# A change to a kernel

A Trainium2 kernel in raw Bass. Each change is traced through the code before it is run; then its result is given, and at the end why.

## The inputs

From the reference program:

~~~python
kernel_name = 'mk_decoder_preln_d2_seqx_r4_d52c7d'
~~~

The reference program's inputs, by name, type and shape:

~~~text
x: float32 [2, 1024, 256]
ctx_1024: float32 [2, 64, 256]
L0_attn_Wq: float32 [256, 1024]
L0_attn_Wkv: float32 [256, 2048]
L0_attn_Wo: float32 [1024, 256]
L0_attn_bo: float32 [256]
L0_attn_rel_emb: float32 [32, 16]
L0_xattn_Wq: float32 [256, 512]
L0_xattn_Wk: float32 [256, 512]
L0_xattn_Wv: float32 [256, 512]
L0_xattn_Wo: float32 [512, 256]
L0_xattn_bo: float32 [256]
L0_ffn_norm_weight: float32 [256]
L0_ffn_gate_weight: bfloat16 [8, 256]
L0_ffn_gate_bias: bfloat16 [8]
L0_ffn_mlp1_weight: bfloat16 [8, 512, 256]
L0_ffn_mlp1_bias: bfloat16 [8, 512]
L0_ffn_mlp2_weight: bfloat16 [8, 256, 256]
L0_ffn_mlp2_bias: bfloat16 [8, 256]
L1_attn_la_wqs: float32 [16, 256, 64]
L1_attn_la_wks: float32 [16, 256, 64]
L1_attn_la_wvs: float32 [16, 256, 64]
L1_attn_la_pw: float32 [1024, 256]
L1_attn_la_pb: float32 [256]
L1_attn_la_g: float32 [256]
L1_attn_la_b: float32 [256]
L1_attn_lf_w1: float32 [256, 1024]
L1_attn_lf_b1: float32 [1024]
L1_attn_lf_w2: float32 [1024, 256]
L1_attn_lf_b2: float32 [256]
L1_attn_lf_g: float32 [256]
L1_attn_lf_b: float32 [256]
L1_attn_sa_wqs: float32 [16, 256, 64]
L1_attn_sa_wks: float32 [16, 256, 64]
L1_attn_sa_wvs: float32 [16, 256, 64]
L1_attn_sa_pw: float32 [1024, 256]
L1_attn_sa_pb: float32 [256]
L1_attn_sa_g: float32 [256]
L1_attn_sa_b: float32 [256]
L1_attn_pf_w1: float32 [256, 1024]
L1_attn_pf_b1: float32 [1024]
L1_attn_pf_w2: float32 [1024, 256]
L1_attn_pf_b2: float32 [256]
L1_attn_pf_g: float32 [256]
L1_attn_pf_b: float32 [256]
L1_xattn_W_qa: float32 [8, 256, 256]
L1_xattn_b_qa: float32 [8, 256]
L1_xattn_W_ka: float32 [8, 256, 256]
L1_xattn_b_ka: float32 [8, 256]
L1_xattn_W_va: float32 [8, 256, 256]
L1_xattn_b_va: float32 [8, 256]
L1_xattn_W_qt: float32 [8, 256, 256]
L1_xattn_b_qt: float32 [8, 256]
L1_xattn_W_kt: float32 [8, 256, 256]
L1_xattn_b_kt: float32 [8, 256]
L1_xattn_W_vt: float32 [8, 256, 256]
L1_xattn_b_vt: float32 [8, 256]
L1_xattn_W_o: float32 [8, 256, 256]
L1_xattn_b_o: float32 [8, 256]
L1_xattn_W_ffn: float32 [8, 256, 256]
L1_xattn_b_ffn: float32 [8, 256]
L1_xattn_gamma: float32 [8, 256]
L1_xattn_beta: float32 [8, 256]
L1_xattn_gating_factor: float32 [8]
L1_ffn_Wg: float32 [256, 8]
L1_ffn_A: float32 [8, 256, 16]
L1_ffn_B: float32 [8, 16, 256]
~~~

## The kernel

This version passes the check below. Parts that the changes do not touch are left out, as marked.

~~~python
import math
from contextlib import ExitStack
import numpy as np
import concourse.bass as bass
from concourse import mybir
F32 = mybir.dt.float32
F32R = mybir.dt.float32r
BF16 = mybir.dt.bfloat16
ALU = mybir.AluOpType
ACT = mybir.ActivationFunctionType
AX = mybir.AxisListType
P = 128
D = 256
KC = D // P
B, T = 2, 1024
N = B * T
CH = 512
# ... lines 18 to 20 left out
CP = PT * P
NP = N // CP
BP = T // CP
EPS = 1e-5
H0, DH = 16, 64
HP = H0 // 2
NKEY = 64
XH, WIN = 8, 4
WK = NKEY // WIN
E0, I0 = 8, 256
LIMIT, ALPHA = 7.0, 1.702
SEG = 32
FF = 1024
EH, EHD = 8, 32
# ... lines 35 to 38 left out
FILL = 16
ROUTED = E0 * N + (E0 - 1) * CP
FILLS = -(-ROUTED // P // FILL)
class Signals:
    def __init__(self, nc, phase):
        self.nc, self.phase, self.made, self.ctx = nc, phase, {}, ExitStack()
    def __call__(self, name):
        if name not in self.made:
            self.made[name] = self.ctx.enter_context(self.nc.semaphore(f"{self.phase}_{name}"))
# ... lines 48 to 56 left out
class Banks:
    def __init__(self, sig, banks, units):
        self.sig, self.banks, self.units = sig, banks, units
        self.at = {u: i for i, u in enumerate(units)}
    def __call__(self, stage, n):
        return self.banks[self.at[stage, n] % len(self.banks)]
    def take(self, pe, stage, n):
        i = self.at[stage, n]
        if i >= len(self.banks):
            holder, m = self.units[i - len(self.banks)]
            pe.wait_ge(self.sig(f"{holder}_out"), m + 1)
        return self(stage, n)
class Turns:
    def __init__(self, psum):
        self.psum, self.count, self.unit, self.holder, self.taken = psum, 0, {}, {}, {}
    def add(self, sig, units, banks):
        for stage, n in units:
            bank = min(banks, key=lambda b: self.taken.get(b, -1))
            self.unit[sig.phase, stage, n] = bank, self.holder.get(bank)
            self.holder[bank] = sig, stage, n
            self.taken[bank] = self.count
            self.count += 1
    def of(self, sig):
        return TurnsOf(self, sig)
class TurnsOf:
    def __init__(self, turns, sig):
        self.turns, self.sig = turns, sig
    def __call__(self, stage, n):
        return self.turns.psum[:, self.turns.unit[self.sig.phase, stage, n][0], :]
    def take(self, pe, stage, n):
        held = self.turns.unit[self.sig.phase, stage, n][1]
        if held:
            sig, holder, m = held
            pe.wait_ge(sig(f"{holder}_out"), m + 1)
        return self(stage, n)
# ... lines 92 to 102 left out
def norm_buffers(sb, name, tiles=PT):
# ... lines 104 to 106 left out
    tiles = st.shape[1]
# ... lines 108 to 117 left out
    tiles = rs.shape[1]
# ... lines 119 to 134 left out
def part_columns(pe, sig, banks, stage, n, rows, ident, dt=F32):
    bank = banks.take(pe, stage, n)
    if dt != F32:
        bank = bank.bitcast(dt)
    for k in range(KC):
        for t in range(PT):
            last = pe.transpose(bank[:, (k * PT + t) * P:(k * PT + t + 1) * P], rows[:, t, k * P:(k + 1) * P], ident[:, :])
    last.then_inc(sig(f"{stage}_ps"), 1)
def part_projected(pe, sig, banks, stage, s, weight, cols, count):
    for u in range(count // 2):
        bank = banks.take(pe, stage, s * (count // 2) + u)
# ... lines 146 to 151 left out
def part_rows(pe, sig, banks, stage, n, cols, weight, pieces, width=D):
    bank = banks.take(pe, stage, n)
# ... lines 154 to 160 left out
def split_projected(pe, sig, banks, stage, s, weight, cols, count, parts=None):
    terms = passes(KC)
    for u in parts or range(count // 2):
        bank = banks.take(pe, stage, s * (count // 2) + u)
# ... lines 165 to 170 left out
def split_rows(pe, sig, banks, stage, n, cols, weight, pieces):
    terms = passes(pieces)
    bank = banks.take(pe, stage, n)
# ... lines 174 to 178 left out
def prepare(nc, A, S, K, psum, hT, raw, W):
    ident, identb, mhalf = K["ident"], K["identb"], K["mhalf"]
    with ExitStack() as ctx:
        sig = Signals(nc, "s")
# ... lines 183 to 187 left out
        ctxT, pe_, hc = sb("ctxT", [P, KC, P]), sb("pe", [P, KC, NKEY]), sb("hc", [P, KC, P])
# ... lines 189 to 197 left out
        ek = sb("ek", [P, B, 2, KC, 4 * NKEY])
        ev = sb("ev", [P, B, D])
# ... lines 200 to 205 left out
        with nc.Block() as block:
            @block.sync
            def _(sp):
# ... lines 209 to 213 left out
                sp.dma_start(S["ek"].rearrange("b p n -> p b n"),
                             ek[:, :, :, :, :].rearrange("p b s m k -> p b (s m k)")).then_inc(sig("st"), 16)
                sp.wait_ge(sig("ev_out"), 1)
                sp.dma_start(S["ev"].rearrange("b p n -> p b n"), ev[:, :, :]).then_inc(sig("st"), 16)
# ... lines 218 to 224 left out
            def _(g):
# ... lines 226 to 233 left out
                for b in range(B):
                    g.tensor_tensor(hc[:, :, b * NKEY:(b + 1) * NKEY], ctxT[:, :, b * NKEY:(b + 1) * NKEY],
# ... lines 236 to 238 left out
                g.memset(ek[:, :, :, :, :], 0.0).then_inc(sig("zeroed"), 1)
                rstd(3)
            @block.scalar
            def _(a):
# ... lines 243 to 262 left out
                for hd in range(2):
                    for hp in range(4):
                        keys = psum[hd * DH:(hd + 1) * DH, 4, hp * P:(hp + 1) * P].rearrange("p (w k) -> p w k", k=WK)
                        last = a.activation(kb[hd * DH:(hd + 1) * DH, :, hp, hd * WK:(hd + 1) * WK], keys, ACT.Copy)
# ... lines 267 to 281 left out
            def _(pe):
# ... lines 283 to 307 left out
                for s in range(2):
                    for b in range(B):
                        for k in range(KC):
                            last = pe.matmul(psum[s * NKEY:(s + 1) * NKEY, 0, b * D:(b + 1) * D],
                                             ctxT[:, k, b * NKEY:(b + 1) * NKEY], wev[:, s, k, :],
# ... lines 313 to 349 left out
            def _(v):
# ... lines 351 to 361 left out
                for hd in range(2):
                    for hp in range(4):
                        vals = psum[hd * DH:(hd + 1) * DH, 5, hp * P:(hp + 1) * P].rearrange("p (w k) -> p w k", k=WK)
                        last = v.tensor_copy(vb[hd * DH:(hd + 1) * DH, :, hp, hd * WK:(hd + 1) * WK], vals)
# ... lines 366 to 368 left out
                chain(v.tensor_scalar(gate[:, :], gate[:, :], EHD ** -0.5, None, ALU.mult))
                for s in range(2):
                    v.wait_ge(sig("ek_ps"), s + 1)
                    for m in range(KC):
# ... lines 373 to 377 left out
                        chain(v.tensor_scalar(t1[:, i, :], t1[:, i, :], gate[:, 0:1] if s else EHD ** -0.5, None, ALU.mult))
                    for hd in range(4):
                        rows = slice(hd * EHD, (hd + 1) * EHD)
                        for b in range(B):
                            last = v.tensor_copy(ek[rows, b, s, :, hd * NKEY:(hd + 1) * NKEY],
                                                 t1[rows, 2 * s:2 * s + 2, b * NKEY:(b + 1) * NKEY])
                        last.then_inc(sig("ek_out"), 1)
                v.wait_ge(sig("ev_ps"), 1)
                v.tensor_tensor(ev[:, :, :], psum[:, 0, :].rearrange("p (b n) -> p b n", b=B),
# ... lines 387 to 392 left out
                for u, (c, k) in enumerate(units):
                    v.wait_ge(sig("hT_hi"), u + 1)
                    cols = slice(c * CH, (c + 1) * CH)
                    v.tensor_tensor(hT[1][:, k, cols], psum[:, empty[u][0], :], hT[0][:, k, cols].bitcast(F32), ALU.subtract)
        return [sig]
def self_attention(nc, A, S, K, psum, early):
    ident = K["ident"]
    with ExitStack() as ctx:
# ... lines 401 to 408 left out
        KT = T // P
        GQ = 2 * P
        strip = sb("strip", [P, 2, 2, STRIP])
        QH, QL, KH, KL = (sb(n, [P, B, T], F32R, lies) for n, lies in (("QH", 32), ("QL", 32), ("KH", 96), ("KL", 96)))
        V = sb("V", [P, B, KT, P])
# ... lines 414 to 416 left out
        pT = sb("pT", [P, 2, 2, KT, GQ])
        o = sb("o", [P, 2, GQ])
        blocks = [(pair, b) for pair in range(HP) for b in range(B)]
        tiles = [(pair, b, qt) for pair, b in blocks for qt in range(KT)]
        NI, NG = len(tiles), len(tiles) // 2
        parts = [("k", 0), ("k", 1), ("q", 0), ("q", 1)] + [("v", c) for c in range(KT // 2)]
        NU = len(parts)
# ... lines 424 to 430 left out
        def probs(st, j):
            n, hl = st // 2, st % 2
            qt = tiles[n][2]
            return pT[:, n // 2 % 2, hl, 4 * j:4 * j + 4, (qt % 2) * P:(qt % 2 + 1) * P]
        sig = Signals(nc, "a")
# ... lines 436 to 438 left out
        with nc.Block() as block:
            @block.sync
            def _(sp):
# ... lines 442 to 452 left out
                for g in range(NG):
# ... lines 454 to 462 left out
                    if NG // 2 <= g < NG // 2 + FILLS:
                        i = g - NG // 2
                        sp.wait_ge(early["have"]("fill"), 1)
                        rows = slice(i * FILL, min((i + 1) * FILL, ROUTED // P))
                        part = S["xs"].rearrange("(p n) d -> p n d", p=P)[:, rows, :].rearrange("p n d -> p (n d)")
# ... lines 468 to 470 left out
                    if g == NG - 7:
                        sp.wait_ge(sig(f"st{(g - 1) % 2}"), 16 * ((g - 1) // 2 + 1))
                        load_rows(sp, early["have"], 0, early["rows"])
# ... lines 474 to 480 left out
            def _(pe):
                def scores(n):
# ... lines 483 to 487 left out
                    q = slice(qt * P, (qt + 1) * P)
                    for c in range(2):
                        k = slice(c * CH, (c + 1) * CH)
                        for i, (qq, kk) in enumerate(((QH, KH), (QL, KH), (QH, KL))):
                            for hl in range(2):
                                rows = slice(hl * DH, (hl + 1) * DH)
                                last = pe.matmul(scores_banks(hl)[:, c, :], qq[rows, b, q], kk[rows, b, k],
# ... lines 495 to 507 left out
                def values(g, half):
# ... lines 509 to 515 left out
                    for kt in range(half * KT // 2, (half + 1) * KT // 2):
                        for hl in range(2):
                            rows = slice(hl * DH, (hl + 1) * DH)
                            last = pe.matmul(bank_o[rows, 0:GQ], V[:, b, kt, rows], pT[:, g % 2, hl, kt, :],
# ... lines 520 to 522 left out
                def project(u):
# ... lines 524 to 530 left out
                    tok = slice(b * T + c * CH, b * T + (c + 1) * CH)
                    if what in "qk":
                        col = slice(0, P) if what == "q" else slice(P, 2 * P)
                        for i, (ws, hs, k) in enumerate(terms):
                            last = pe.matmul(bank, W[:, ws, k, col], hT[hs][:, k, tok], start=i == 0, stop=i == len(terms) - 1)
                    else:
                        for t in range(2):
                            tile = slice(b * T + (2 * c + t) * P, b * T + (2 * c + t + 1) * P)
# ... lines 539 to 635 left out
            def _(v):
# ... lines 637 to 656 left out
                def project(u):
# ... lines 658 to 660 left out
                    if what == "k":
                        tok = slice(c * CH, (c + 1) * CH)
                        last = v.tensor_tensor(KL[:, b, tok], bank, KH[:, b, tok].bitcast(F32), ALU.subtract)
                    elif what == "q":
                        tok = slice((1 - c) * CH, (2 - c) * CH)
                        last = v.scalar_tensor_tensor(QL[:, b, tok], bank[:, ::-1], -DH ** -0.5, QH[:, b, tok].bitcast(F32),
                                                      ALU.mult, ALU.subtract)
                    else:
                        rows = V[:, b, 2 * c:2 * c + 2, :]
                        last = v.tensor_tensor(rows, rows, bank.rearrange("p (t s n) -> p t s n", t=2, s=2)[:, :, 1, :], ALU.add)
# ... lines 671 to 702 left out
def load_rows(sp, have, s, rows):
    for dst, src in rows:
        sp.dma_start(dst, src).then_inc(have(f"rows{s}"), 16)
# ... lines 706 to 708 left out
def mixture_rows(A, S, slots, s):
    oT, x, wkeys, wvals = slots[s % 2]
    tok = slice(s * CP, (s + 1) * CP)
    return [(oT[:, :, :], S["oT"][:, :, tok].rearrange("h p n -> p h n")),
            (x[:, :, :], A["x"][tok, :].rearrange("(t p) d -> p t d", p=P)),
# ... lines 714 to 726 left out
def mixture_early(nc, ctx, A, S):
# ... lines 728 to 738 left out
    early["rows"] = mixture_rows(A, S, [early["slot"]], 0)
# ... lines 740 to 748 left out
class OneBank:
    def __init__(self, bank):
        self.bank = bank
    def __call__(self, stage, n):
        return self.bank
    def take(self, pe, stage, n):
        return self.bank
CROSSED = (2 * KC * FF + 3 * HP * CP + 2 * H0 * SEG + 2 * PT * D) * 4 + 2 * LINE
def mixture_places(at, made):
# ... lines 758 to 768 left out
    pT = made("pT", [P, CP], F32, at)
    at = max(at + CP * 4, crossed + CROSSED)
    return {"x1": x1, "h": h, "hT": hT, "pr": pr, "pT": pT, "end": at}
def part_scores(pe, sig, banks, s, cols, wkeys):
    bank = banks.take(pe, "bs", s)
# ... lines 774 to 778 left out
def first_mixture_tile(nc, A, K, bank, early, sb, past, projected):
    ident, mhalf = K["ident"], K["mhalf"]
    sig, have = early["sig"], early["have"]
    banks = OneBank(bank)
    at = early["end"]
    where = early["places"] = mixture_places(at, lambda name, shape, dt, at: nc.alloc_sbuf_tensor_at(f"b_{name}", shape, dt, offset=at))
    x1, h, hT, pr, pT = (where[n] for n in ("x1", "h", "hT", "pr", "pT"))
# ... lines 786 to 807 left out
    def scalar(a, k):
# ... lines 809 to 814 left out
        elif k == 5:
            a.wait_ge(sig("bp_ps"), 1)
            a.activation(pT[:, :], bank[:, 0:CP], ACT.Copy).then_inc(sig("bp_out"), 1)
# ... lines 818 to 854 left out
def cross_and_mixture(nc, ctx, A, S, K, psum, early, old):
    ident, identb, mhalf, rev = K["ident"], K["identb"], K["mhalf"], K["rev"]
    sig, have = early["sig"], early["have"]
# ... lines 858 to 874 left out
    h, hT, pr, pT = (places[n] for n in ("h", "hT", "pr", "pT"))
# ... lines 876 to 910 left out
    best, at = sb("best", [P, PT, E0]), sb("at", [P, PT, E0], mybir.dt.uint32)
    place, gap, ratio = sb("place", [P, NP, 2, PT]), sb("gap", [P, PT]), sb("ratio", [P, PT])
# ... lines 913 to 922 left out
    NU = (N * 2 - E0) // CP + E0
    upto, full, limit = sb("upto", [P, E0, E0]), sb("full", [P, E0, E0]), sb("limit", [P, E0])
    turn_i, turn = sb("turn_i", [P, NU], mybir.dt.int32), sb("turn", [P, NU])
    tiles, ends, skipped = sb("tiles", [P, E0]), sb("ends", [P, E0]), sb("skipped", [P, E0])
# ... lines 927 to 931 left out
    def order(r):
        a, b, c = r, r - 1, r - 2
        every = [("ay", a + 1), ("mT", c), ("mg", c), ("bT", a), ("bp", b), ("by", b), ("bs", a), ("mr", c), ("ay_rest", a + 1)]
        if r == 0:
            every = [("ay", 1), ("ay_rest", 1)]
        if r == NP + 1:
            every += [("mc", 0), ("br", 0)]
        return [(stage, s) for stage, s in every if 0 <= s < NP and not (s == 0 and stage in ("bT", "bp", "bs"))]
    every_round = range(NP + 2)
    turns = Turns(psum)
    following = Signals(nc, "g")
    for r in every_round:
        for stage, s in order(r):
            if stage != "ay_rest":
                turns.add(sig, [(stage, s)], range(8))
    ahead = 2
    every_unit = range(-ahead - 1, NU)
    for i in every_unit:
        if i + ahead + 1 < NU:
            turns.add(sig, [("xt", i + ahead + 1)], range(8))
        if 0 <= i + ahead < NU:
            turns.add(sig, [("ug", i + ahead)], range(8))
            turns.add(sig, [("ul", i + ahead)], range(8))
        if i >= 0:
            turns.add(sig, [("m2", i)], range(8))
    turns.add(following, [("dT", 0)] + [("dq", u) for u in range(4)] + [("dk", u) for u in range(4)], range(8))
    banks = turns.of(sig)
    def loaded(eng, s):
        if s < 2:
            eng.wait_ge(have(f"rows{s}"), 16 * 4)
        else:
            eng.wait_ge(sig(f"lx{s % 3}"), 16 * 2 * ((s - 2) // 3 + 1))
    def loaded_context(eng, s):
        if s < 2:
            eng.wait_ge(have(f"rows{s}"), 16 * 4)
# ... lines 967 to 970 left out
    def sync(sp, then):
        def fetch(s):
            tok = slice(s * CP, (s + 1) * CP)
# ... lines 974 to 976 left out
            sp.dma_start(oT[:, :, :], S["oT"][:, :, tok].rearrange("h p n -> p h n")).then_inc(sig(f"lx{s % 3}"), 16)
            sp.dma_start(x[:, :, :], A["x"][tok, :].rearrange("(t p) d -> p t d", p=P)).then_inc(sig(f"lx{s % 3}"), 16)
# ... lines 979 to 983 left out
        def store(s):
            r = s % 2
            rows = then["rows"][:, s, :, :] if s < 2 else x3[:, r, :, :]
            sp.wait_ge(sig("x3"), s + 1)
            sp.dma_start(S["x3"][s * CP:(s + 1) * CP, :].rearrange("(t p) d -> p t d", p=P),
                         rows).then_inc(sig(f"st{r}"), 16)
            grid = S["x3p"].rearrange("(b i s t l) d -> b s l i t d", b=B, i=SEG, s=BP, t=PT)
            for l in range(P // SEG):
                sp.dma_start(grid[s // BP, s % BP, l, :, :, :],
                             rows[l * SEG:(l + 1) * SEG, :, :]).then_inc(sig(f"st{r}"), 16)
# ... lines 994 to 1029 left out
    def tensor(pe, then):
# ... lines 1031 to 1036 left out
        def attention(stage, s):
            if stage == "ay":
                loaded(pe, s)
                pe.wait_ge(have("wo"), 16)
                banks.take(pe, "ay", s)
# ... lines 1042 to 1051 left out
            elif stage == "bp":
                pe.wait_ge(sig("b_probs"), s + 1)
                bank = banks.take(pe, "bp", s)
# ... lines 1055 to 1058 left out
            elif stage == "by":
                loaded_context(pe, s)
                pe.wait_ge(sig("bp_out"), s + 1)
                bank = banks.take(pe, "by", s)
                for t in range(PT):
                    last = pe.matmul(bank[:, t * D:(t + 1) * D], pT[:, t * P:(t + 1) * P], wvals[s % 3][:, :], start=True, stop=True)
                last.then_inc(sig("by_ps"), 1)
        def routing(stage, s):
            if stage == "br":
                pe.wait_ge(sig("made"), 9)
                pe.transpose(banks.take(pe, "br", 0)[0:NB, 0:P], b1l[:, :], ident[:, :]).then_inc(sig("br_ps"), 1)
# ... lines 1070 to 1072 left out
            elif stage == "mg":
                pe.wait_ge(sig("mT_out"), s + 1)
                pe.wait_ge(have("gate"), 16 * 3)
                bank = banks.take(pe, "mg", s)
# ... lines 1077 to 1081 left out
            elif stage == "mr":
# ... lines 1083 to 1086 left out
                bank = banks.take(pe, "mr", s)
# ... lines 1088 to 1095 left out
            elif stage == "mc":
                pe.wait_ge(sig("m_seen"), NP)
                pe.matmul(banks.take(pe, "mc", 0)[:, 0:E0], ones[:, :], seen[:, NP, :], start=True, stop=True).then_inc(sig("mc_ps"), 1)
# ... lines 1099 to 1108 left out
        def up(j):
            e = expert[j]
            pe.wait_ge(sig("xt_out"), j + 1)
            for half, stage in enumerate(("ug", "ul")):
                bank = banks.take(pe, stage, j)
# ... lines 1114 to 1123 left out
        def down(j):
            e = expert[j]
            pe.wait_ge(sig("m_lo"), j + 1)
            bank = banks.take(pe, "m2", j)
# ... lines 1128 to 1152 left out
    def scalar(a, then):
# ... lines 1154 to 1175 left out
        for r in every_round:
# ... lines 1177 to 1196 left out
            if 0 < b < NP:
                a.wait_ge(sig("bp_ps"), b + 1)
                a.wait_ge(sig("by_ps"), b)
                a.activation(pT[:, :], banks("bp", b)[:, 0:CP], ACT.Copy).then_inc(sig("bp_out"), 1)
# ... lines 1201 to 1296 left out
    def vector(v, then):
# ... lines 1298 to 1352 left out
        def two_best(s):
# ... lines 1354 to 1363 left out
            chain(v.tensor_copy(place[:, s, :, :], at[:, :, 0:2].rearrange("p t k -> p k t")))
            if s:
                v.wait_ge(sig("m_spot"), s)
            chain(v.tensor_tensor(chosen[:, :, :], over_tiles(eight[:, :], 2 * PT),
                                  spread(place[:, s, :, :].rearrange("p k t -> p (k t)"), E0), ALU.is_equal))
# ... lines 1369 to 1411 left out
        def refound():
            chain(v.tensor_tensor(moved[:, :], ends[:, :], tiles[:, :], ALU.subtract))
            chain(v.scalar_tensor_tensor(moved[:, :], moved[:, :], float(CP), region[:, :], ALU.mult, ALU.subtract))
            chain(v.tensor_tensor(match[:, :, :], over_tiles(eight[:, :], NP * 2 * PT),
                                  spread(place[:, :, :, :].rearrange("p s k t -> p (s k t)"), E0), ALU.is_equal))
# ... lines 1417 to 1420 left out
        def combined(s):
# ... lines 1422 to 1436 left out
            rows = then["rows"][:, s, :, :] if s < 2 else x3[:, r, :, :]
            v.tensor_tensor(rows, x2[:, s, :, :], mo[:, :, :], ALU.add).then_inc(sig("x3"), 1)
# ... lines 1439 to 1515 left out
    return {"signals": [sig, have], "routed": routed, "rows_stored": rows_stored, "where": where, "following": following, "turns": turns, "sync": sync, "tensor": tensor,
            "scalar": scalar, "gpsimd": gpsimd, "vector": vector}
def group_attentions(nc, A, S, K, psum, before):
# ... lines 1519 to 1524 left out
    sig, have = before["following"], Signals(nc, "gw")
# ... lines 1526 to 1536 left out
        both = over(holder, name, [P, 2, pieces, width], F32R, lies)
# ... lines 1538 to 1541 left out
    qT, kT = over("crossed", "qT", [P, HP, CP]), over("crossed", "kT", [P, HP, CP])
# ... lines 1543 to 1589 left out
    turns = before["turns"]
    turns.add(sig, units, range(8))
    banks = turns.of(sig)
# ... lines 1593 to 1598 left out
        at = s % NP * CP
# ... lines 1600 to 1609 left out
    def load_projections(sp, step):
        if 0 <= step < 2 * PIECES:
            i, part = (WK_, WV)[step // PIECES], step % PIECES
            cols = slice(part % 2 * 512, (part % 2 + 1) * 512)
# ... lines 1614 to 1624 left out
    def sync(sp, then):
        def fetch(s):
            if local(s):
                sp.wait_ge(sig("dl_h"), PT * (s - 1))
            else:
                sp.wait_ge(sig("e_pb"), s - 1)
                sp.wait_ge(sig("dT_ps"), s - 1)
                sp.wait_ge(sig("st"), stores(((s - NP) // BP + 1) * BP))
            dst, rows = rows_in(s)
            sp.dma_start(dst, rows).then_inc(sig(f"ld_{'x' if local(s) else 'e'}{s % 2}"), 16)
# ... lines 1635 to 1645 left out
        def store(s):
            at = s % NP * CP
            sp.wait_ge(sig("result"), s + 1)
            if local(s):
                grid = S["a2p"].rearrange("(b i s t l) d -> b s l i t d", b=B, i=SEG, s=BP, t=PT)
                for l in range(P // SEG):
                    sp.dma_start(grid[s // BP, s % BP, l, :, :, :],
# ... lines 1653 to 1697 left out
    def tensor(pe, then):
        def scores(s, t):
            for par in range(2):
                bank = banks.take(pe, "ds", 4 * s + 2 * t + par)
                half_rows = slice(par * DH, (par + 1) * DH)
                for m in range(HP):
                    for q in range(P // SEG):
                        tok = slice(t * P + q * SEG, t * P + (q + 1) * SEG)
                        last = pe.matmul(bank[q * SEG:(q + 1) * SEG, m * SEG:(m + 1) * SEG],
                                         qT[half_rows, m, tok], kT[half_rows, m, tok], start=True, stop=True)
                last.then_inc(sig("ds_ps"), 1)
        def values(s, t):
            pe.wait_ge(sig("d_turned"), PT * s + t + 1)
            pe.wait_ge(sig("dv_out"), 4 * s + 2 * (t + 1))
            if t == 0:
                for g in range(P // SEG):
                    banks.take(pe, "do", 4 * s + g)
            for m in range(HP):
                for par in range(2):
                    for g in range(P // SEG):
                        part = slice(g * SEG, (g + 1) * SEG)
                        last = pe.matmul(banks("do", 4 * s + g)[par * DH:(par + 1) * DH, (t * HP + m) * SEG:(t * HP + m + 1) * SEG],
                                         val[part, t, (2 * m + par) * DH:(2 * m + par + 1) * DH],
                                         prT[part, t, par * HP + m, :], start=True, stop=True)
                        if t == PT - 1 and m == HP - 1 and par == 1:
                            last.then_inc(sig("do_ps"), 1)
        def own_values(s, t):
            pe.wait_ge(sig("w_lo"), ready(s, WV))
            for n in range(2):
                bank = banks.take(pe, "dv", 4 * s + 2 * t + n)
# ... lines 1728 to 1780 left out
    def scaled_queries(a, s, units):
        for u in units:
# ... lines 1783 to 1785 left out
            a.activation(qT[:, 2 * u:2 * u + 2, :], halves(banks("dq", 4 * s + u)), ACT.Copy,
# ... lines 1787 to 1924 left out
    def keys(v, s, us):
# ... lines 1926 to 1938 left out
    def vector(v, then, combined):
        chain = Chain(v, sig("v_chain"))
        def shifted(s, t):
            if s:
                v.wait_ge(sig("d_turned"), PT * (s - 1) + t + 1)
            for par in range(2):
                n = 4 * s + 2 * t + par
                v.wait_ge(sig("ds_ps"), n + 1)
                sc = banks("ds", n)[:, 0:HP * SEG].rearrange("p (m k) -> p m k", k=SEG)
                heads = slice(par * HP, (par + 1) * HP)
# ... lines 1949 to 1981 left out
        for s in range(NG + 1):
# ... lines 1983 to 2001 left out
            if front and back:
                keys(v, s, (0, 1))
# ... lines 2004 to 2007 left out
            if front and back:
                keys(v, s, (2, 3))
# ... lines 2010 to 2028 left out
                low_columns(v, "dT", s + 1, eT)
            if front:
                inverse(s, 1)
                transposed(s, 0)
            if back:
                low_hidden(s - 1, (0,))
            if not back:
                combined(NP - 3)
            if front:
                transposed(s, 1)
            if not back:
                combined(NP - 2)
            if back:
                low_hidden(s - 1, (1,))
            if back:
                low_hidden(s - 1, (2, 3))
            if s == 1:
                low_part(v, 0, W2)
            if s == NP - 1:
                low_part(v, 1, WK_)
            if s == NP:
                low_part(v, 1, PW)
            if s == NG - 1:
                then["low_parts"](v)
            if front:
                outputs(s, range(4))
            if back and front:
                last_sum(s - 1)
            if not back:
                combined(NP - 1)
            if back and front:
                last_norm(s - 1)
            if s == NG - 1:
                then["first_norm"](v)
        then["steps_vector"](v, last_sum, last_norm)
    return {"rows": x, "load_queries": load_queries, "load_projections": load_projections, "load_output": load_output, "load_rest": load_rest, "first_units": first_units,
            "high_part": lambda a, i: high_part(a, 0, i), "first_columns": lambda a: high_columns(a, 0),
            "first_queries": lambda a, units: scaled_queries(a, 0, units), "root": root,
            "residual": residual, "first_stats": first_sums, "first_norm": first_norm,
            "low_part": lambda v, i: low_part(v, 0, i), "low_columns": lambda v: low_columns(v, "dT", 0, eT),
            "first_keys": lambda v, units: keys(v, 0, units), "free": room["attended"],
            "signals": [sig, have], "sig": sig, "where": where, "turns": turns, "tiles": NG, "sync": sync, "tensor": tensor,
            "scalar": scalar, "gpsimd": gpsimd, "vector": vector}
def context_and_low_rank(nc, A, S, K, psum, out, before, stored):
    ident, mhalf, rev = K["ident"], K["mhalf"], K["rev"]
    sig, have = Signals(nc, "e"), Signals(nc, "ew")
    past, where, NG = before["sig"], dict(before["where"], free=before["free"]), before["tiles"]
    def over(holder, name, shape, dt=F32):
        made = nc.alloc_sbuf_tensor_at(f"e_{name}", shape, dt, offset=where[holder])
        where[holder] += (math.prod(shape[1:]) * 4 + 31) // 32 * 32
        return made
    def sb(name, shape, dt=F32):
        return over("free", name, shape, dt)
    wq, cs = over("wq", "wq", [P, 4, KC, D]), over("wq", "cs", [P, 2, T])
    x = over("wk", "x", [P, NP, PT, D])
    wq2 = over("wv", "wq2", [P, 4, 2, KC, D], F32R)
    hT = over("eT", "hT", [P, 2, KC, CP], F32R)
    qT = over("qT", "qT", [P, 2, 2, KC, CP])
    ek, ev = over("kT", "ek", [P, B, 2, KC, 4 * NKEY]), over("pw", "ev", [P, B, D])
    pr = over("val", "pr", [P, PT, EH, P])
    turned = over("pr", "turned", [P, 2, KC, CP])
    HR = 3
    h = over("e", "h", [P, HR, PT, D])
    pT = over("pw", "pT", [P, EH, CP])
    vec, bias = over("pw", "vec", [P, 4, D]), over("pw", "bias", [P, 2, D], F32R)
    wf = over("w1", "wf", [P, KC, D])
    fw, fb = over("w1", "fw", [P, KC, E0 * R + E0]), over("w1", "fb", [P, 1, D])
    y, f = (over("w1", n, [P, PT, D]) for n in ("y", "f"))
    gT, fT = (over("w1", n, [P, KC, CP]) for n in ("gT", "fT"))
    oT = over("w1", "oT", [P, KC, CP])
    x5, o = over("w2", "x5", [P, 2, PT, D]), over("w2", "o", [P, 2, PT, D])
    wo = over("w2", "wo", [P, KC, D])
    hw, hwT = over("w2", "hw", [P, PT, E0 * R]), over("w2", "hwT", [P, 1, CP])
    bq, gb = sb("bq", [P, 4, KC]), sb("gb", [P, 2, KC])
    even, mean = sb("even", [P, P]), sb("mean", [P, P], F32R)
    HALF = P // 2
    NU = PT * KC
    nmx, total = sb("nmx", [P, NU, 4]), sb("total", [P, NU, 4])
    en, yn, fn = (norm_buffers(sb, n) for n in ("en", "yn", "fn"))
    best, at = sb("best", [P, PT, E0]), sb("at", [P, PT, E0], mybir.dt.uint32)
# ... lines 2109 to 2120 stand in the diff
        return [(stage, p, n) for stage, p, n in every if 0 <= p < NP]
    every_step = range(NP + 2)
    per = {"eq": 4, "es": NU, "ep": NU, "eo": KC}
    turns = before["turns"]
    last = NG - 1
    turns.add(past, [("dy", last)], range(8))
    turns.add(sig, [("eT", 0)] + [("eq", i) for i in range(4)] + [("gb", 0)], range(8))
    turns.add(past, [("fT", last)] + [("f1", 4 * last + i) for i in range(4)], range(8))
    turns.add(sig, [("es", i) for i in range(NU)], range(7))
    turns.add(past, [("fy", last)], range(7))
# ... lines 2131 to 2137 stand in the diff
        sp.wait_ge(past("dq_ps"), 4 * NG)
        sp.dma_start(wq[:, :, :, :], A["e_wq"]).then_inc(have("wq"), 16)
        sp.dma_start(bq[:, :, :], A["e_bq"]).then_inc(have("cs"), 16)
        sp.dma_start(cs[:, :, :], A["e_cs"]).then_inc(have("cs"), 16)
        sp.wait_ge(past("dk_ps"), 4 * NG)
        sp.wait_ge(past("st"), count)
        for s in range(NP - 2):
            load_rows(sp, have, s, rows[s])
        sp.wait_ge(past("ds_ps"), 4 * NG)
        sp.dma_start(ek[:, :, :, :, :].rearrange("p b s m k -> p b (s m k)"), S["ek"].rearrange("b p n -> p b n")).then_inc(have("k"), 16)
    def load_last_but_one(sp, count):
        sp.wait_ge(past("st"), count)
        load_rows(sp, have, NP - 2, rows[NP - 2])
        sp.wait_ge(past("dy_ps"), NG)
        sp.dma_start(vec[:, :, :], A["e_vec"]).then_inc(have("vec"), 16)
        sp.dma_start(ev[:, :, :], S["ev"].rearrange("b p n -> p b n")).then_inc(have("v"), 16)
        sp.wait_ge(past("f1_ps"), 4 * NG)
        sp.dma_start(wf[:, :, :], A["e_wf"]).then_inc(have("wf"), 16)
        sp.dma_start(fw[:, :, :], A["f_w"]).then_inc(have("f"), 16)
        sp.dma_start(fb[:, 0, :], A["f_b"]).then_inc(have("f"), 16)
        sp.wait_ge(past("fy_ps"), NG)
        sp.dma_start(wo[:, :, :], A["e_wo"]).then_inc(have("wo"), 16)
    def load_last(sp, count):
        sp.wait_ge(past("st"), count)
        load_rows(sp, have, NP - 1, rows[NP - 1])
    def sync(sp):
        grid = out.rearrange("b (j s t l) d -> b s l j t d", j=SEG, s=BP, t=PT)
        for s in range(NP):
            sp.wait_ge(sig("fo_out"), s + 1)
            for l in range(P // SEG):
                sp.dma_start(grid[s // BP, s % BP, l, :, :, :],
                             o[l * SEG:(l + 1) * SEG, s % 2, :, :]).then_inc(stored(f"st{s % 2}"), 16)
        for r in range(2):
            sp.wait_ge(stored(f"st{r}"), 16 * (P // SEG) * NP // 2)
    def attention(pe, stage, s, i):
        n = s * per.get(stage, 1) + i
        if stage == "eT":
            pe.wait_ge(sig("en_h"), PT * (s + 1))
            part_columns(pe, sig, banks, "eT", s, h[:, s % HR, :, :], ident)
        elif stage == "eq":
            pe.wait_ge(sig("eT_out"), s + 1)
            pe.wait_ge(sig("w_lo"), i + 1)
            bank = banks.take(pe, "eq", n)
            terms = passes(KC)
            for m in range(KC):
                for j, (wp, cp, k) in enumerate(terms):
                    last = pe.matmul(bank[:, m * CP:(m + 1) * CP], wq2[:, i, wp, k, m * P:(m + 1) * P], hT[:, cp, k, :],
# ... lines 2185 to 2198 stand in the diff
            bank = banks.take(pe, "ep", n)
            for j in range(4):
                last = pe.transpose(bank[:, j * P:(j + 1) * P], pr[:, t, 4 * m + j, :], ident[:, :])
            last.then_inc(sig("ep_ps"), 1)
        elif stage == "eo":
            pe.wait_ge(sig("ep_out"), NU * (s + 1))
# ... lines 2205 to 2212 stand in the diff
        bank = banks.take(pe, stage, s)
        for t in range(PT):
            pe.matmul(bank[:, t * D:(t + 1) * D], mean[:, :], bias[:, row, :], start=True, stop=False)
            for k in range(KC):
                last = pe.matmul(bank[:, t * D:(t + 1) * D], cols[:, k, t * P:(t + 1) * P], weight[:, k, :],
                                 start=False, stop=k == KC - 1)
        last.then_inc(sig(f"{stage}_ps"), 1)
    def vector_columns(pe):
        pe.wait_ge(have("vec"), 16)
        bank = banks.take(pe, "gb", 0)
        for i in range(2):
            for k in range(KC):
                last = pe.transpose(bank[:, (i * KC + k) * P:(i * KC + k + 1) * P], vec[:, 1 + i, k * P:(k + 1) * P], ident[:, :])
        last.then_inc(sig("gb_ps"), 1)
    def behind(pe, stage, s):
        if stage == "ey":
            pe.wait_ge(sig("eo_out"), KC * (s + 1))
            pe.wait_ge(have("wo"), 16)
            pe.wait_ge(sig("b_lo"), 1)
            biased_rows(pe, "ey", s, oT, wo, 0)
        elif stage == "gT":
            pe.wait_ge(sig("yn_h"), PT * (s + 1))
            part_columns(pe, sig, banks, "gT", s, y, ident)
        elif stage == "ew":
            pe.wait_ge(sig("gT_out"), s + 1)
            pe.wait_ge(have("wf"), 16)
            biased_rows(pe, "ew", s, gT, wf, 1)
        elif stage == "fT":
            pe.wait_ge(sig("fn_h"), PT * (s + 1))
            part_columns(pe, sig, banks, "fT", s, f, ident)
        elif stage == "fl":
            pe.wait_ge(sig("fT_out"), s + 1)
            pe.wait_ge(have("f"), 32)
            part_rows(pe, sig, banks, "fl", s, fT, fw, KC, width=E0 * R + E0)
        elif stage == "fh":
            pe.wait_ge(sig("fl_out"), s + 1)
            bank = banks.take(pe, "fh", s)
            for t in range(PT):
                last = pe.transpose(bank[:, t * P:(t + 1) * P], hw[:, t, :], ident[:, :])
            last.then_inc(sig("fh_ps"), 1)
        elif stage == "fo":
            pe.wait_ge(sig("fh_out"), s + 1)
            part_rows(pe, sig, banks, "fo", s, hwT, fb, 1)
    def first_queries(pe):
        attention(pe, "eT", 0, 0)
        for i in range(4):
# ... lines 2259 to 2265 stand in the diff
            for stage, p, n in order(s):
                if (stage, p) == ("es", 0):
                    continue
                if stage in ("eT", "eq", "es", "ep", "eo"):
                    attention(pe, stage, p, n)
                else:
                    behind(pe, stage, p)
    def high_parts(a):
        a.wait_ge(have("wq"), 16)
        a.wait_ge(past("dv_ps"), 4 * NG)
        for i in range(4):
            a.activation(wq2[:, i, 0, :, :], wq[:, i, :, :], ACT.Copy).then_inc(sig("w_hi"), 1)
    def high_columns(a, s):
        a.wait_ge(sig("eT_ps"), s + 1)
        if s:
            a.wait_ge(sig("eq_ps"), 4 * s)
        a.activation(hT[:, 0, :, :], halves(banks("eT", s)), ACT.Copy).then_inc(sig("eT_hi"), 1)
    def first_columns(a):
        high_columns(a, 0)
        a.wait_ge(sig("even"), 1)
        a.activation(mean[:, :], even[:, :], ACT.Copy).then_inc(sig("b_hi"), 1)
        a.wait_ge(have("vec"), 16)
        for i, row in enumerate((0, 3)):
            a.activation(bias[:, i, :], vec[:, row, :], ACT.Copy).then_inc(sig("b_hi"), 1)
        a.wait_ge(sig("gb_ps"), 1)
        a.activation(gb[:, :, :], banks("gb", 0).rearrange("p (i k q) -> p i k q", i=2, k=KC)[:, :, :, 0],
                     ACT.Copy).then_inc(sig("gb_out"), 1)
    def scalar(a):
        def columns(stage, s, cols, reader, count):
            a.wait_ge(sig(f"{stage}_ps"), s + 1)
            if s:
                a.wait_ge(sig(reader), count * s)
            a.activation(cols[:, :, :], halves(banks(stage, s)), ACT.Copy).then_inc(sig(f"{stage}_out"), 1)
        def ranks(s):
            a.wait_ge(sig("fh_ps"), s + 1)
            if s:
                a.wait_ge(sig("fo_ps"), s)
            a.activation(hwT[:, 0, :], banks("fh", s)[:, 0:CP], ACT.Copy).then_inc(sig("fh_out"), 1)
        def exps(s, i):
            t, m = i // KC, i % KC
            a.wait_ge(sig("e_max"), NU * s + i + 1)
            if s:
                a.wait_ge(sig("ep_ps"), NU * (s - 1) + i + 1)
            bank = banks("es", NU * s + i)
            for j in range(4):
                last = a.activation(pr[:, t, 4 * m + j, :], bank[:, j * P:(j + 1) * P], ACT.Exp,
                                    bias=nmx[:, i, j:j + 1], accum_out=total[:, i, j:j + 1])
            last.then_inc(sig("es_out"), 1)
        def probs(s, i):
            t, m = i // KC, i % KC
            a.wait_ge(sig("ep_ps"), NU * s + i + 1)
            if s:
                a.wait_ge(sig("eo_ps"), KC * s)
            a.activation(pT[:, 4 * m:4 * m + 4, t * P:(t + 1) * P],
                         banks("ep", NU * s + i).rearrange("p (h q) -> p h q", h=4), ACT.Copy).then_inc(sig("ep_out"), 1)
        def scaled_columns(s):
            a.wait_ge(sig("gT_ps"), s + 1)
            if s:
                a.wait_ge(sig("ew_ps"), s)
            else:
                a.wait_ge(sig("gb_out"), 1)
            for k in range(KC):
                last = a.activation(gT[:, k, :], halves(banks("gT", s))[:, k, :], ACT.Identity,
                                    scale=gb[:, 0, k:k + 1], bias=gb[:, 1, k:k + 1])
            last.then_inc(sig("gT_out"), 1)
        def two_exponentials(s):
            a.wait_ge(sig("f_gap"), s + 1)
            a.activation(ratio[:, :], gap[:, :], ACT.Exp).then_inc(sig("f_exp"), 1)
        for s in every_step:
            front, back, tail = 0 <= s < NP, 0 < s <= NP, s > 1
            last = s == NP - 1
            if front:
                exps(s, 0)
                exps(s, 1)
            if back and not last:
                scaled_columns(s - 1)
            if 0 < s + 1 < NP:
                high_columns(a, s + 1)
            if front:
                exps(s, 2)
# ... lines 2346 to 2368 left out
    def queries(g, s, kind):
        g.wait_ge(sig("eq_out"), 4 * s + 2 * (kind + 1))
        g.tensor_tensor(qT[:, s % 2, kind, :, :], qT[:, s % 2, kind, :, :], turned[:, kind, :, :], ALU.add).then_inc(sig("e_q"), 1)
# ... lines 2372 to 2396 left out
    def first_stats(v, s):
        v.wait_ge(have(f"rows{s}"), 16)
# ... lines 2399 to 2407 left out
    def rotated(v, s, i):
        kind, sw = i // 2, i % 2
# ... lines 2410 to 2412 left out
        if s > 1:
            v.wait_ge(sig("es_ps"), NU * (s - 1))
        dst = turned[:, kind, :, :] if sw else qT[:, s % 2, kind, :, :]
        for m in range(KC):
            last = v.scalar_tensor_tensor(dst[:, m, :], banks("eq", 4 * s + i)[:, m * CP:(m + 1) * CP],
                                          bq[:, i, m:m + 1], cs[:, sw, s % BP * CP:(s % BP + 1) * CP], ALU.add, ALU.mult)
# ... lines 2419 to 2427 left out
    def low_parts(v):
        v.memset(even[:, :], 1.0 / HALF).then_inc(sig("even"), 1)
# ... lines 2430 to 2436 left out
    def first_rotated(v, kind):
        v.wait_ge(have("cs"), 32)
        rotated(v, 0, 2 * kind)
        rotated(v, 0, 2 * kind + 1)
    def vector(v, last_sum, last_norm):
        chain = Chain(v, sig("v_chain"))
        def highest(s, i):
            v.wait_ge(sig("es_ps"), NU * s + i + 1)
            if s:
                v.wait_ge(sig("es_out"), NU * (s - 1) + i + 1)
            sc = banks("es", NU * s + i).rearrange("p (h k) -> p h k", h=4)
# ... lines 2448 to 2473 left out
        def two_best(s):
            v.wait_ge(sig("fl_ps"), s + 1)
            ranks = tiles_of(banks("fl", s))
# ... lines 2477 to 2481 left out
            chain(v.tensor_scalar(place[:, :, :], at[:, :, 0:2], -1.0, float(E0), ALU.mult, ALU.add))
            for i, part in enumerate((one, second)):
                chain(v.tensor_tensor(part[:, :, :], over_tiles(rev[:, :], PT), spread(place[:, :, i], E0), ALU.is_equal))
        def weighted(s):
            ranks = tiles_of(banks("fl", s))
# ... lines 2487 to 2503 left out
        for i, row in enumerate((0, 3)):
            last = v.tensor_tensor(bias[HALF:P, i, :], vec[HALF:P, row, :], bias[HALF:P, i, :].bitcast(F32), ALU.subtract)
# ... lines 2506 to 2579 left out
        last = context_and_low_rank(nc, A, S, K, psum, out, groups, stored)
# ... lines 2581 to 2605 left out
def program(nc, A, out):
    def scratch(name, shape, dt=F32):
        return nc.dram_tensor(name, shape, dt, kind="Internal").ap()
    S = {"table": scratch("table", [H0, 2 * T]),
         "wkeys": scratch("wkeys", [B * WIN, P, KC * P]), "wvals": scratch("wvals", [B * WIN, P, D]),
         "ek": scratch("ek", [B, P, 2 * KC * 4 * NKEY]), "ev": scratch("ev", [B, P, D]),
# ... lines 2612 to 2614 left out
    with ExitStack() as ctx:
# ... lines 2616 to 2618 left out
        psum = ctx.enter_context(nc.psum_tensor("psum", [P, 8, 512], F32))
# ... lines 2620 to 2638 left out
def _tables():
# ... lines 2640 to 2642 left out
    pos = np.arange(NKEY, dtype=f32)[:, None]
    ang = pos / np.power(f32(10000.0), f32(2.0) * np.arange(D // 2, dtype=f32) / f32(D))
    sinus = np.zeros((NKEY, D), f32)
    sinus[:, 0::2], sinus[:, 1::2] = np.sin(ang), np.cos(ang)
    freq = f32(1.0) / np.power(f32(10000.0), np.arange(0, EHD, 2, dtype=f32) / f32(EHD))
    def rotary(at):
        ang = at.astype(f32)[:, None] * freq[None, :]
        ang = np.concatenate([ang, ang], -1)
        sign = np.where(np.arange(EHD) % 2 == 0, f32(-1.0), f32(1.0))
        both = np.stack([np.cos(ang), np.sin(ang) * sign])
        return np.tile(both.transpose(2, 0, 1), (P // EHD, 1, 1)).astype(f32)
    n = np.arange(T)
    strided = n % SEG * SEG + n // SEG
    return {"hot": hot, "posT": _pieces(sinus.T), "e_kcs": rotary(np.tile(np.arange(NKEY), B)), "e_cs": rotary(strided),
# ... lines 2657 to 2662 left out
def _layout(i):
    e = 3
    x = i["x"]
    ctxT = _pieces(i["ctx_1024"].reshape(B * NKEY, D).T)
# ... lines 2667 to 2679 left out
    A = {
# ... lines 2681 to 2692 left out
        "e_bv": np.concatenate([np.broadcast_to(xw[n], (NKEY, D)) for n in ("b_va", "b_vt")]),
# ... lines 2694 to 2708 left out
def kernel(**inputs):
# ... lines 2710 to 2713 left out
    for name, a in {**_layout({k: np.asarray(v) for k, v in inputs.items()}), **_tables()}.items():
        a = np.ascontiguousarray(a)
        arrays[f"in_{name}"] = a
        A[name] = nc.dram_tensor(f"in_{name}", a.shape, mybir.dt.from_np(a.dtype), kind="ExternalInput").ap()
    out = nc.dram_tensor("out", (B, T, D), F32, kind="ExternalOutput").ap()
    program(nc, A, out)
    return run_bass_kernel_spmd(nc, [arrays], core_ids=[0]).results[0]["out"]
~~~

## The check

Each version is built for the chip and then run in the instruction-level simulator with its race detector on. The run must end, and the outputs must be finite and agree with the reference within bounds. A version can fail by a data race, a semaphore race, a deadlock, NaN or inf, wrong values, a read of memory that it has not written, or a refusal by the build. The simulator fills memory that was never written with NaN and refuses most reads of bytes that still belong to an earlier tile.

## Change 1, to the kernel above

~~~diff
--- before.py
+++ after.py
@@ -2109,12 +2109,12 @@
     place, gap, ratio, share = sb("place", [P, PT, 2]), sb("gap", [P, PT]), sb("ratio", [P, PT]), sb("share", [P, 2, PT])
     one, second, comb = (sb(n, [P, PT, E0]) for n in ("one", "second", "comb"))
     def order(s):
-        every = [("es", s, n) for n in range(NU)] + [
+        every = [("es", s, n) for n in range(0, NU, 2)] + [
             ("gT", s - 1, 0), ("eT", s + 1, 0), ("ep", s, 0), ("ew", s - 1, 0), ("ep", s, 1), ("eq", s + 1, 0),
             ("ep", s, 2), ("eq", s + 1, 1), ("ep", s, 3), ("eq", s + 1, 2), ("fh", s - 2, 0), ("eo", s, 0), ("eo", s, 1),
             ("eq", s + 1, 3), ("fo", s - 2, 0), ("fT", s - 1, 0), ("ey", s, 0), ("fl", s - 1, 0)]
         if s >= NP - 1:
-            every = [("es", s, n) for n in range(NU)] + [
+            every = [("es", s, n) for n in range(0, NU, 2)] + [
                 ("ep", s, 0), ("gT", s - 1, 0), ("ep", s, 1), ("ew", s - 1, 0), ("ep", s, 2), ("ep", s, 3),
                 ("eo", s, 0), ("eo", s, 1), ("ey", s, 0), ("fh", s - 2, 0), ("fo", s - 2, 0),
                 ("fT", s - 1, 0), ("fl", s - 1, 0)]
@@ -2131,7 +2131,7 @@
     for s in every_step:
         for stage, p, n in order(s):
             if (stage, p) != ("es", 0):
-                turns.add(sig, [(stage, p * per.get(stage, 1) + n)], (7,) if stage == "fl" else range(7))
+                turns.add(sig, [(stage, p * per.get(stage, 1) + n + i) for i in range(2 if stage == "es" else 1)], (7,) if stage == "fl" else range(7))
     banks = turns.of(sig)
     rows = [[(x[:, s, :, :], S["x4p"][s * CP:(s + 1) * CP, :].rearrange("(t p) d -> p t d", p=P))] for s in range(NP)]
     def load(sp, count):
@@ -2185,14 +2185,20 @@
                                      start=j == 0, stop=j == len(terms) - 1)
             last.then_inc(sig("eq_ps"), 1)
         elif stage == "es":
-            t, m = i // KC, i % KC
+            t = i // 2
             pe.wait_ge(sig("e_q"), 2 * (s + 1))
             pe.wait_ge(have("k"), 16)
-            bank = banks.take(pe, "es", n).rearrange("p (h k) -> p h k", h=4)
-            for kind in range(2):
-                last = pe.matmul(bank[:, :, kind * NKEY:(kind + 1) * NKEY], qT[:, s % 2, kind, m, t * P:(t + 1) * P],
-                                 ek[:, s // BP, kind, m, :].rearrange("p (h k) -> p h k", h=4), start=True, stop=True)
-            last.then_inc(sig("es_ps"), 1)
+            sides = [banks.take(pe, "es", n + par).rearrange("p (m h k) -> p m h k", m=KC, h=2) for par in range(2)]
+            for m in range(KC):
+                for kind in range(2):
+                    for par in range(2):
+                        rows, keys = slice(par * HALF, (par + 1) * HALF), slice(par * 2 * NKEY, (par + 1) * 2 * NKEY)
+                        last = pe.matmul(sides[par][:, m, :, kind * NKEY:(kind + 1) * NKEY],
+                                         qT[rows, s % 2, kind, m, t * P:(t + 1) * P],
+                                         ek[rows, s // BP, kind, m, keys].rearrange("p (h k) -> p h k", h=2),
+                                         start=True, stop=True)
+                        if m == KC - 1 and kind == 1:
+                            last.then_inc(sig("es_ps"), 1)
         elif stage == "ep":
             t, m = i // KC, i % KC
             pe.wait_ge(sig("e_probs"), n + 1)
@@ -2205,8 +2211,8 @@
             pe.wait_ge(have("v"), 16)
             bank = banks.take(pe, "eo", n)
             for j in range(4):
-                hd = 4 * i + j
-                last = pe.matmul(bank[j * EHD:(j + 1) * EHD, 0:CP], ev[:, s // BP, hd * EHD:(hd + 1) * EHD], pT[:, hd, :],
+                hd, place = 4 * i + j, 4 * (j // 2) + 2 * i + j % 2
+                last = pe.matmul(bank[j * EHD:(j + 1) * EHD, 0:CP], ev[:, s // BP, hd * EHD:(hd + 1) * EHD], pT[:, place, :],
                                  start=True, stop=True)
             last.then_inc(sig("eo_ps"), 1)
     def biased_rows(pe, stage, s, cols, weight, row):
@@ -2259,7 +2265,7 @@
             attention(pe, "eq", 0, i)
         vector_columns(pe)
     def first_scores(pe):
-        for i in range(NU):
+        for i in range(0, NU, 2):
             attention(pe, "es", 0, i)
     def tensor(pe):
         for s in every_step:
~~~

### Trace

1. The diff, hunk by hunk.
 - `order(s)`: es entries go from n in 0..NU-1 to n in 0, 2, NU-1 excluded.
 - `turns.add` loop: one es entry now adds two units; every other stage adds one.
 - `attention`, stage "es": takes two PSUM banks, splits the contraction into row halves 0-63 and 64-127, reorders heads across the two banks, and increments `es_ps` twice per call. Touches qT, ek and new local names `rows`, `keys`, `sides`.
 - stage "eo": reads `pT[:, place, :]` in place of `pT[:, hd, :]`.
 - `first_scores`: calls es with i = 0, 2, ... only.

2. Constants. `part_columns` puts KC*PT blocks of P columns into one 512-column bank. `pT[:, t * P:(t + 1) * P]` uses two tiles, so PT = 2, CP = 256, NP = 8, BP = 4. KC = 2, hence NU = 4. `range(0, NU, 2)` gives 0 and 2, and `t = i // 2` gives 0 and 1, which matches `i // KC` for both units of a pair.

3. Do the turn units keep their names and order? In step s = 1 the old calls added ("es",4), 5, 6, 7. The new ones add for n=0: 1*4+0+0 = 4 and 5; for n=2: 6 and 7. At s = 7: 28..31. For ("eq", s+1, 1) the inner list has one element with i = 0, giving (s+1)*4+1 as before. The es units of p = 0 are still added as four by `turns.add(sig, [("es", i) for i in range(NU)], range(7))`, and `first_scores` takes 0+0, 0+1, 2+0, 2+1. The sequence of added units is identical, so every bank and every holder is identical.

4. Are the two banks of one call different? `Turns.add` picks the bank with the lowest `taken`. The bank just given to unit n holds the highest count, and seven banks are available, so unit n+1 gets another. This matters because par 0 and par 1 run in different row tiles. The Trainium skill's page on PSUM says two TensorE writes from different row tiles into one bank × quadrant at once raise an error. Here par 0 writes only `sides[0]` and par 1 only `sides[1]`, so no bank sees both row tiles within a call. A later owner of either bank, whatever its row tile, first waits for `es_out` of that unit. Closed.

5. Can taking both banks ahead of any matmul deadlock? For s ≥ 1, the units on banks 0-6 before es are, going back: ey(s-1), fT, fo, eq(s,3), eo1(s-1), eo0(s-1), fh. The holders seven units back are thus fh for es0, eo0 for es1, eo1 for es2 and eq(s,3) for es3. `fh_out` was already demanded by `fo`, `eo_out` by ey (`pe.wait_ge(sig("eo_out"), KC * (s + 1))`), and eq(s,3)'s consumption precedes `e_q` = 2*(s+1), which the call itself waits for first. At s = 1 the fh and fo units do not exist, so the count reaches further back: es0 ← an ep unit, es1 ← eq or eo. The `ep_out` values are needed by eo(0). All are met without any es_ps of the current step. s = 7 follows step 6, which has the first ordering, so the same list holds. At s = 8 and 9 the filter `p < NP` drops es.

6. Step 0 of the same question. Before es0 the eight-bank sequence is eq0..eq3, gb, fT, f1 ×4. The oldest banks are eq2, eq3, gb, fT, and if one of these lies on bank 7 the chain shifts by one, to f1 unit 0 at most for es3. es0 may now wait for gb: `gb_out` comes from `first_columns`, which waits for `eT_ps`, `even`, `vec` and `gb_ps`, none of them es. fT and f1 units belong to the previous phase and were issued before by turn order. The call sites in that phase are left out, but the only new edges run from es0 to es1's holder and from es2 to es3's holder; the printed producer, that of `gb_out`, does not wait on `es_ps`. No cycle is found.

7. `es_ps` counting. With m = 1, kind = 1 the increment fires for par 0 and then par 1: two per call, eight loop trips. Call i = 0 at s = 0 yields 1 and 2; call i = 2 yields 3 and 4; s = 7 ends at 32. `highest(s, i)` waits for NU*s + i + 1. For i = 0 that is the increment of bank `sides[0]`'s last matmul (m=1, kind=1, par=0), and i = 1 is `sides[1]`'s last. Are the earlier matmuls of that bank finished? The skill's TensorE page states matmuls start and complete in program order, row tiles included, so one increment on a bank's last matmul covers the earlier ones. When the count is 1, par 1's last matmul may still be writing `sides[1]` while VectorE reads `sides[0]`: different banks, no collision.

8. Reuse of qT. `rotated` waits `es_ps` ≥ NU*(s-1) for s > 1. At s = 2 that is 4, reached only by the last matmul of step 0, which by completion order covers both row halves of slot 0. Closed.

9. Operand legality. The stationary operand is qT[rows, ..., 128 columns]: 64 partitions starting at 0 or 64. The moving operand is ek[rows, b, kind, m, keys] viewed as h=2, k=64: 64 partitions, same start, 128 columns. The output is `[:, m, :, kind*64:(kind+1)*64]` of a (m 2, h 2, k 128) view: 128 partitions × 2 × 64 = 128 columns within one bank. Counts agree and starts are legal row-tile positions (0/64). Both operands stay F32 as before. Each matmul has start=True and stop=True on disjoint columns, so the clearing of the bank's written bits harms no accumulation.

10. Is the contraction complete with half the rows? `prepare` zeroes ek, then writes `ek[rows, b, s, :, hd * NKEY:(hd + 1) * NKEY]` with rows hd*32..hd*32+31. Heads 0 and 1 of a chunk occupy rows 0-63 and columns 0-127; heads 2 and 3 rows 64-127 and columns 128-255. `keys` = par*128..par*128+127 pairs exactly with `rows`. The omitted products were with zeros. Each score equals the old one.

11. Which head sits where? Bank par, block 2m+h, holds head 4m + 2par + h. `highest` and `exps` view a bank as four blocks of 128, each one head with both kinds side by side, so maximum and sum stay per head. `exps(s, i)` writes `pr[:, t, 4 * m + j, :]` with its own m = i % 2 = par and j the block: place 4par + 2m + h. ep and `probs` carry place to pT unchanged.
 In eo, head hd = 4i + j has m = i, par = j // 2, h = j % 2; `place` = 4*(j//2) + 2*i + j%2. Head 0 → 0; head 2 → 4; head 4 → 2; head 5 → 3; head 7 → 7. All match. The output rows and ev columns still use hd and j, so oT keeps its order.
 The normalising lines on pr are left out; nmx and total are indexed by unit and block, as pr is by place. No printed line in between uses a true head number.

12. Does eo read pT early? eo 0 now reads places 0, 1, 4, 5. It waits `ep_out` ≥ NU*(s+1), all four pieces of both tiles. `probs` of the next step waits `eo_ps` ≥ KC*s, both eo units. Closed in both directions.

13. Names. `rows`, `keys` and `place` become locals of `attention`; no other branch there reads the outer ones, and `two_best` keeps its own buffer `place`. `HALF` is assigned in the enclosing function before any call. No buffer grows.

14. Weighing. No fault is found on the printed lines. The riskiest access is the pair of row tiles writing PSUM concurrently; it closes on the `min(banks, key=...)` line, which gives the two units different banks. Next is the head permutation, closed by `place`. The residual risk lies in the unseen normalisation lines and the call site of `first_scores`. The forecast is that the version passes.

Verdict before the run: it passes the check (chance of passing: 92 in 100).

### Result

The version passed the check. It also gave the right result on a Trainium2 chip.

## Why change 1 passed

A near version failed with a data race:

~~~text
PsumBankConflict: PSUM bank conflict (core 0): PE WRITE(psum) and the earlier PE WRITE(psum) both use PSUM bank 0, partitions 0-31, and nothing orders them: the earlier instruction is PE instruction #14965 and engine PE is only synchronized with PE instructions through #14916. PSUM collision: two Tensor Engine matmuls from different row tiles (stationary operands at SBUF partitions 0 and 32, tiling mode 32x32) write the same PSUM bank quadrant (partitions 0-31 and 0-31) without ordering. The PE array runs different row tiles of one tiling mode concurrently; on trn2 this is NRT error 1004 (PSUM_COLLISION) at 4 or more fp32 columns per matmul and silently wrong sums at 1-2 columns.
[cut]
~~~

From that version to this one (the hunks that bear on the fault; 3 others are left out):

~~~diff
--- before.py
+++ after.py
@@ -2132,5 +2132,5 @@
         for stage, p, n in order(s):
             if (stage, p) != ("es", 0):
-                turns.add(sig, [(stage, p * per.get(stage, 1) + n)], (7,) if stage == "fl" else range(7))
+                turns.add(sig, [(stage, p * per.get(stage, 1) + n + i) for i in range(2 if stage == "es" else 1)], (7,) if stage == "fl" else range(7))
     banks = turns.of(sig)
     rows = [[(x[:, s, :, :], S["x4p"][s * CP:(s + 1) * CP, :].rearrange("(t p) d -> p t d", p=P))] for s in range(NP)]
@@ -2186,17 +2186,18 @@
             last.then_inc(sig("eq_ps"), 1)
         elif stage == "es":
-            t, m = i // KC, i % KC
+            t = i // 2
             pe.wait_ge(sig("e_q"), 2 * (s + 1))
             pe.wait_ge(have("k"), 16)
-            bank = banks.take(pe, "es", n)
-            for kind in range(2):
-                for q in range(P // EHD):
-                    tok = slice(t * P + q * EHD, t * P + (q + 1) * EHD)
-                    for hd in range(4):
-                        rows = slice(hd * EHD, (hd + 1) * EHD)
-                        last = pe.matmul(bank[q * EHD:(q + 1) * EHD, (2 * hd + kind) * NKEY:(2 * hd + kind + 1) * NKEY],
-                                         qT[rows, s % 2, kind, m, tok], ek[rows, s // BP, kind, m, hd * NKEY:(hd + 1) * NKEY],
+            sides = [banks.take(pe, "es", n + par).rearrange("p (m h k) -> p m h k", m=KC, h=2) for par in range(2)]
+            for m in range(KC):
+                for kind in range(2):
+                    for par in range(2):
+                        rows, keys = slice(par * HALF, (par + 1) * HALF), slice(par * 2 * NKEY, (par + 1) * 2 * NKEY)
+                        last = pe.matmul(sides[par][:, m, :, kind * NKEY:(kind + 1) * NKEY],
+                                         qT[rows, s % 2, kind, m, t * P:(t + 1) * P],
+                                         ek[rows, s // BP, kind, m, keys].rearrange("p (h k) -> p h k", h=2),
                                          start=True, stop=True)
-            last.then_inc(sig("es_ps"), 1)
+                        if m == KC - 1 and kind == 1:
+                            last.then_inc(sig("es_ps"), 1)
         elif stage == "ep":
             t, m = i // KC, i % KC
~~~

The scores now come from two row tiles, partitions 0-63 and 64-127, whose matmuls are issued alternately with no wait between them. The version would break if both wrote one bank. `sides = [banks.take(pe, "es", n + par)...]` gives each `par` its own unit. The units are added consecutively, and `min(banks, key=...)` over seven banks gives them different banks. Reuse of either bank waits for that unit's `es_out`.

The near version took one `bank` and looped `for hd in range(4)` with `rows = slice(hd * EHD, (hd + 1) * EHD)`, so four row tiles wrote the same quadrant `q`. Its message reports stationary operands at partitions 0 and 32, both writing bank 0, partitions 0-31. These are likely `hd` 0 and 1 at `q` 0; the message gives no source line. Disjoint columns did not help.

The deciding rule is in the message and in the Trainium skill's PSUM page: different row tiles must not write one bank quadrant at once. The kernel before the change used all 128 partitions as one row tile, so the hazard could not arise within its scores.

Values hold because `ek` is zero outside each head's rows, and `place` in "eo" follows the new head order. The chip run passed as well.

The trace in hindsight. The forecast was right, and step 4 decided it. Step 5 is false for s = 1: "es0 ← an ep unit, es1 ← eq or eo". Seven units back over banks 0-6, es0 follows eq(1,1), es1 ep(0,3), es2 eq(1,2) and es3 eo(0,0). The quoted holders fit s = 2, where fh and fo are also absent. No holder needs an `es_ps` of the current step, so the conclusion stands.

Steps 6 and 11 rested in part on left-out lines: the call site of `first_scores` and the normalisation. The pass settles the deadlock doubt and the head-order doubt for this build. Step 2 inferred PT from use.

To carry over. When a matmul's contraction is split over row tiles, check that tiles running without a wait between them write different PSUM banks or quadrants; disjoint columns are not enough. Where the split reorders heads, follow the new order to its last reader.
